# A change to a kernel

A Trainium2 kernel in raw Bass for eight cores. Each change is traced through the code before it is run; then its result is given, and at the end why.

## The inputs

From the reference program:

~~~python
kernel_name = 'mk_conv_preact_d4_conv_nhwc256_r4_4f69e1'
~~~

The reference program's inputs, by name, type and shape, before any split over the cores:

~~~text
x: float32 [2, 64, 64, 64]
L0_conv_kernel: float32 [3, 3, 2, 32, 64]
L0_conv_bias: float32 [64]
L1_conv_W: float32 [64, 64]
L2_conv_W: float32 [64, 64]
L3_conv_W_in: float32 [256, 64]
L3_conv_conv_w: float32 [128, 1, 4]
L3_conv_conv_b: float32 [128]
L3_conv_W_out: float32 [64, 128]
~~~

## The kernel

This version passes the check below. Parts that the changes do not touch are left out, as marked.

~~~python
from contextlib import ExitStack
import concourse.bass as bass
from concourse import mybir
F32 = mybir.dt.float32
F16 = mybir.dt.float16
U32 = mybir.dt.uint32
ALU = mybir.AluOpType
ACT = mybir.ActivationFunctionType
CORES = 8
B, IMG, C = 2, 64, 64
SHARES = CORES // B
T = IMG * IMG
HALVES = 2
HC = HALVES * C
HT = T // HALVES
HROWS = IMG // HALVES
QT = T // SHARES
SEAMS = SHARES
CTX = C // 2
LAYERS = 2
BANK = 512
CHUNKS = HT // BANK
TILES = T // 128
HTILES = HT // 128
DI = 128
TAPS = 4
GN_EPS = 1e-5
SIM_EPS = 1e-12
XN_SCALE = 256.0
P_SCALE = 2.0 ** 14
RELU_SCALE = P_SCALE ** 0.5 / XN_SCALE ** 2
T_SCALE = 16.0
EXPONENT = 0x7F800000
STEP_TILES = 4
GROUPS = T // BANK
PCOLS = STEP_TILES * BANK
COLUMNS = 2
def blocks_in_order():
    order = []
    for g in range(0, GROUPS, COLUMNS):
        own = range(g, g + COLUMNS)
        inner = [(a, q) for a in own for q in own if q <= a]
        if g:
            inner.sort(key=lambda block: block[0] == block[1])
        order += inner + [(a, q) for a in range(g + COLUMNS, GROUPS) for q in own]
    return order
BLOCKS = blocks_in_order()
STEPS = len(BLOCKS)
TURNED = [step for step, (a, g) in enumerate(BLOCKS) if a != g]
AHEAD = 2
TURN_LAG = 2
R_SLOTS, P_SLOTS, H_SLOTS, TURN_SLOTS = 2, 3, 3, 4
PAIRS = (0, 2)
Y_BANKS, Z_BANKS = (4, 5), (6, 7)
PARTIALS = [(g, a) for g in range(0, GROUPS, COLUMNS) for a in range(g + COLUMNS, GROUPS)]
def is_turned(step):
    return 0 <= step < STEPS and BLOCKS[step][0] != BLOCKS[step][1]
def turned_before(step):
    return sum(k < step for k in TURNED)
def partial_of(step):
    a, g = BLOCKS[step]
    first = g - g % COLUMNS
    return PARTIALS.index((first, a)) if a >= first + COLUMNS else None
def sum_order():
    order = []
    for step in range(STEPS + TURN_LAG):
        if is_turned(step - TURN_LAG):
            a, g = BLOCKS[step - TURN_LAG]
            n = partial_of(step - TURN_LAG)
            order.append(("turned", step - TURN_LAG, ("y", a) if n is None else ("z", n)))
        if step < STEPS:
            order.append(("direct", step, ("y", BLOCKS[step][1])))
    return order
SUMS = sum_order()
FIRST_SUM = {to: (kind, step) for kind, step, to in reversed(SUMS)}
LAST_SUM = {to: (kind, step) for kind, step, to in SUMS}
def emptied_after(to):
    kind, step = LAST_SUM[to]
    return min(step + (TURN_LAG if kind == "turned" else 0) + 1, STEPS - 1)
CROSSED = 2
NORMED = (slice(0, BANK), slice(BANK, 2 * BANK), slice(2 * BANK, HT))
SPREAD_BANKS = (4, 5)
VBATCH = 4
VALUE_BATCHES = HTILES // VBATCH
ROWS = BANK // IMG
LEAD = TAPS
STRIP_ROWS = HROWS + 2
TAP_ROWS = {0: 0, 2: CTX, 1: 2 * CTX}
CENTRE_ROW = 3 * CTX
NORM_PACK = 4
LAST_ROW = (HTILES // NORM_PACK - 1) * HALVES
CONST_WIDTHS = (128, HC, 128, LAST_ROW + 32, SEAMS)
START_WARM = 13
WARM_PRODUCTS = ((0, 11), (10, 3), (6, 8), (10, 12))
OWN = 4
PIECE = QT // OWN
def half_of(h):
    return slice(h * C, (h + 1) * C)
def chunk(n):
    return slice(n * BANK, (n + 1) * BANK)
def own_piece(n):
    return slice(n * PIECE, (n + 1) * PIECE)
def strip_part(n):
    return 0 if n == 0 else n * ROWS + 2, (n + 1) * ROWS + 2
STRIP_INNER = slice(1, IMG - 1)
STRIP_EDGES = (
    (slice(TAP_ROWS[0], TAP_ROWS[0] + CTX), slice(IMG - 1, IMG)),
    (slice(TAP_ROWS[2], TAP_ROWS[2] + CTX), slice(0, 1)),
    (slice(TAP_ROWS[1], CENTRE_ROW + CTX), slice(0, IMG, IMG - 1)),
)
class Chain:
    def __init__(self, eng, sem):
        self.eng, self.sem, self.n = eng, sem, 0
    def link(self, ins):
        self.n += 1
        ins.then_inc(self.sem, 1)
        self.eng.wait_ge(self.sem, self.n)
def build(nc, x, x_strips, constants, conv_k, conv_b, w1, w2, w_in, dw_w, dw_b, w_out, out):
    with ExitStack() as ctx:
        def sb(name, shape, dt=F32):
            return ctx.enter_context(nc.sbuf_tensor(name, shape, dt))
        def sem(name):
            return ctx.enter_context(nc.semaphore(name))
        X = sb("X", [HC, HT])
        Xn = sb("Xn", [HC, HT])
        Hn, Hsq = sb("Hn", [HC, HT]), sb("Hsq", [HC, HT])
        XS = sb("XS", [128, T], F16)
        XR = sb("XR", [128, T], F16)
        TS = sb("TS", [128, HALVES, HTILES, 2 * C], F16)
        consts = sb("consts", [128, sum(CONST_WIDTHS)])
        starts = [sum(CONST_WIDTHS[:i]) for i in range(len(CONST_WIDTHS))]
        ident, quad_mean, strip_mean, tile_rows, mask = (
            consts[:, a:a + n] for a, n in zip(starts, CONST_WIDTHS))
        ones = sb("ones", [128, 128])
        conv_w = sb("conv_w", [128, 3, C])
        conv_seam = sb("conv_seam", [128, 2, SEAMS, C])
        conv_bias = sb("conv_bias", [HC, 1])
        w_diag = sb("w_diag", [HC, LAYERS, HC])
        w_sq = sb("w_sq", [HC, LAYERS, HC])
        w_pow = sb("w_pow", [HC, LAYERS, HC])
        w_scaled = sb("w_scaled", [HC, LAYERS, HC])
        y_unscale = sb("y_unscale", [HC, LAYERS])
        w_in_nat = sb("w_in_nat", [DI, 2, C])
        w_out_nat = sb("w_out_nat", [C, DI])
        dw = sb("dw", [DI, TAPS])
        dw_bias = sb("dw_bias", [DI, 1])
        w_taps_nat = sb("w_taps_nat", [DI, TAPS, C])
        w_taps = sb("w_taps", [128, 2, DI])
        gate_abs = sb("gate_abs", [DI, C])
        gate_max = sb("gate_max", [DI, 1])
        gate_pow = sb("gate_pow", [DI, 1])
        gate_inv = sb("gate_inv", [DI, 1])
        gate_unscale = sb("gate_unscale", [DI, 1])
        gate_nat = sb("gate_nat", [DI, C])
        gate_t = sb("gate_t", [C, DI])
        gate_hi = sb("gate_hi", [2 * C, DI], F16)
        gate_lo = sb("gate_lo", [2 * C, DI], F16)
        w_outT = sb("w_outT", [DI, C])
        bn = sb("bn", [HC, CHUNKS, 6])
        mv = sb("mv", [HC, 2])
        gmean = sb("gmean", [HC, 1])
        dev2 = sb("dev2", [HC, 1])
        eps, unread = sb("eps", [HC, 1]), sb("unread", [HC, 1])
        gvar = sb("gvar", [HC, 1])
        gstd = sb("gstd", [HC, 1])
        rstd0 = sb("rstd0", [HC, 1])
        newton = sb("newton", [HC, 1])
        rhalf = sb("rhalf", [HC, 1])
        mhalf = sb("mhalf", [HC, 1])
        rstd = sb("rstd", [HC, 1])
        nshift = sb("nshift", [HC, 1])
        row_of = sb("row_of", [128, HTILES, HC])
        n2, nrm, nrt, inv = (sb(n, [128, 128]) for n in ("n2", "nrm", "nrt", "inv"))
        TW = sb("TW", [128, HALVES, HTILES, C])
        Rr = [sb(f"R{i}", [128, PCOLS])[:] for i in range(R_SLOTS)]
        Th = [sb(f"Th{i}", [128, PCOLS], F16)[:] for i in range(TURN_SLOTS)]
        Tl = [sb(f"Tl{i}", [128, PCOLS], F16)[:] for i in range(TURN_SLOTS)]
        Pp = [sb(f"P{i}", [128, PCOLS])[:] for i in range(P_SLOTS)]
        Ph = [sb(f"Ph{i}", [128, PCOLS], F16)[:] for i in range(H_SLOTS)]
        Pl = [sb(f"Pl{i}", [128, PCOLS], F16)[:] for i in range(H_SLOTS)]
        strips = sb("strips", [128, HALVES, STRIP_ROWS, IMG])
        strip = [strips[:, h] for h in range(HALVES)]
        seq = sb("seq", [2 * C, LEAD + QT])
        before = sb("before", [HC, TAPS - 1])
        Hs = sb("Hs", [2 * C, QT], F16)
        Su = [Xn[:, own_piece(n)] for n in range(OWN)]
        Sz = [Xn[:, own_piece(OWN + n)] for n in range(OWN)]
        Yg = [Hsq[:, own_piece(n)] for n in range(OWN)]
        PS = ctx.enter_context(nc.psum_tensor("PS", [128, 8, BANK], F32))
        def value_sums(v):
            return PS[:, v, :].rearrange("p (k h d) -> p h k d", h=HALVES, d=C)
        consts_loaded, conv_w_loaded, sim_w_loaded, ssm_w_loaded = (
            sem(n) for n in ("consts_loaded", "conv_w_loaded", "sim_w_loaded", "ssm_w_loaded"))
        x_loaded = [sem(f"x_loaded{n}") for n in range(CHUNKS)]
        strip_loaded = [sem(f"strip_loaded{n}") for n in range(CHUNKS)]
        row_of_zeroed, rows_of_ready = sem("row_of_zeroed"), sem("rows_of_ready")
        ones_ready, zeros_ready, seam_w_ready = sem("ones_ready"), sem("zeros_ready"), sem("seam_w_ready")
        dve_step, epi_step = sem("dve_step"), sem("epi_step")
        wsq_ready, wnorm_ready, wstd_in, wstd_ready, wscaled_ready = (
            sem(n) for n in ("wsq_ready", "wnorm_ready", "wstd_in", "wstd_ready", "wscaled_ready"))
        wgate_ready, gate_lo_ready = sem("wgate_ready"), sem("gate_lo_ready")
        wtaps_ready, wtapsT_ready, w_last_ready = sem("wtaps_ready"), sem("wtapsT_ready"), sem("w_last_ready")
        stats_ready, gmean_ready, dev2_ready, gvar_ready, std_ready, norm_ready = (
            sem(n) for n in ("stats_ready", "gmean_ready", "dev2_ready", "gvar_ready", "std_ready", "norm_ready"))
        strip_dve_ready, strip_act_ready, conv_ready, x_updated = (
            sem(n) for n in ("strip_dve_ready", "strip_act_ready", "conv_ready", "x_updated"))
        h_ready, hsq_ready, hsq_last_ready, n2_ready, n2max_ready, nrm_ready, inv_ready = (
            sem(n) for n in ("h_ready", "hsq_ready", "hsq_last_ready", "n2_ready", "n2max_ready", "nrm_ready", "inv_ready"))
        bc_ready, xn_ready = sem("bc_ready"), sem("xn_ready")
# ... lines 210 to 213 left out
        t_ready, thi_ready, tlo_ready = sem("t_ready"), sem("thi_ready"), sem("tlo_ready")
        s_ready, relu_done, sq_done, ph_done, pl_ready, pv_done, turned_used, x_added, y_used, z_used, tw_ready = (
            sem(n) for n in ("s_ready", "relu_done", "sq_done", "ph_done", "pl_ready", "pv_done", "turned_used", "x_added",
                             "y_used", "z_used", "tw_ready"))
        turned = [sem(f"turned{i}") for i in range(TURN_SLOTS)]
        def nth_turned(layer, step):
            return layer * len(TURNED) + turned_before(step)
        def wait_turned(eng, n):
            eng.wait_ge(turned[n % TURN_SLOTS], 32 * (n // TURN_SLOTS + 1))
        def wait_weights_used(eng, layer, step):
            if is_turned(step):
                eng.wait_ge(pl_ready, nth_turned(layer, step) + 1)
            else:
                eng.wait_ge(pv_done, layer * STEPS + step + 1)
        def wait_summed(eng, layer, to):
            kind, step = LAST_SUM[to]
            if kind == "turned":
                eng.wait_ge(turned_used, nth_turned(layer, step) + 1)
            else:
                eng.wait_ge(pv_done, layer * STEPS + step + 1)
        before_normed, before_ready, seq_first_ready, seq_second_ready, h_hi_ready, h_lo_ready = (
            sem(n) for n in ("before_normed", "before_ready", "seq_first_ready", "seq_second_ready", "h_hi_ready",
# ... lines 236 to 238 left out
        ZEROS = 5
        CONV_LOADS = 7
        block = ctx.enter_context(nc.Block())
        @block.sync
        def _(sp):
# ... lines 244 to 268 left out
            for layer in range(LAYERS):
# ... lines 270 to 275 left out
                for step in TURNED:
                    n = nth_turned(layer, step)
                    slot = n % TURN_SLOTS
                    if n >= TURN_SLOTS:
                        sp.wait_ge(turned_used, n - TURN_SLOTS + 1)
                    for part_ready, part, to in ((ph_done, Ph, Th), (pl_ready, Pl, Tl)):
                        sp.wait_ge(part_ready, n + 1)
                        sp.dma_start_transpose(to[slot].rearrange("p (k r) -> p k r", r=128),
                                               part[n % H_SLOTS]).then_inc(turned[slot], 16)
            for n in range(OWN):
                sp.wait_ge(x_final, n + 1)
# ... lines 287 to 327 left out
        def _(act):
            def group_std(done):
                act.wait_ge(gmean_ready, done)
                nc.scalar.activation(dev2[:], PS[:, 6, 0:1], ACT.Square, bias=mv[:, 0:1], scale=-1.0).then_inc(dev2_ready, 1)
                act.wait_ge(gvar_ready, done)
                nc.scalar.activation(gstd[:], PS[:, 4, 0:1], ACT.Sqrt, bias=eps[:]).then_inc(std_ready, 1)
# ... lines 334 to 344 left out
            for layer in range(LAYERS):
# ... lines 346 to 369 left out
                def relu(step):
                    at = layer * STEPS + step
                    if at >= R_SLOTS:
                        act.wait_ge(sq_done, at - R_SLOTS + 1)
                    for e in range(2):
                        bank = PAIRS[(at * 2 + e) % len(PAIRS)]
                        act.wait_ge(s_ready, at * 2 + e + 1)
                        nc.scalar.activation(Rr[at % R_SLOTS][:, e * 2 * BANK:(e + 1) * 2 * BANK],
                                             PS[:, bank:bank + 2, :].rearrange("p z n -> p (z n)"),
                                             ACT.Relu, scale=RELU_SCALE).then_inc(relu_done, 1)
                def square(step):
                    at = layer * STEPS + step
                    act.wait_ge(relu_done, at * 2 + 2)
                    if at >= P_SLOTS:
                        wait_weights_used(act, *divmod(at - P_SLOTS, STEPS))
                    nc.scalar.activation(Pp[at % P_SLOTS], Rr[at % R_SLOTS], ACT.Square).then_inc(sq_done, 1)
                relu(0)
                for step in range(STEPS):
                    if step + 1 < STEPS:
                        relu(step + 1)
                    square(step)
# ... lines 391 to 403 left out
        def _(dve):
# ... lines 405 to 414 left out
            def group_norm(done, mean_column=0):
                nc.vector.bn_aggr(mv[:], bn[:].rearrange("p n s -> p (n s)")).then_inc(stats_ready, 1)
                dve.wait_ge(dev2_ready, done)
                nc.vector.tensor_copy(gmean[:], PS[:, 6, mean_column:mean_column + 1])
                dve.wait_ge(std_ready, done)
                nc.vector.reciprocal(rstd0[:], gstd[:])
                link(nc.vector.tensor_scalar(gvar[:], PS[:, 4, 0:1], GN_EPS, None, ALU.add))
                nc.vector.scalar_tensor_tensor(out=newton[:], in0=rstd0[:], scalar=rstd0[:, 0:1], in1=gvar[:],
                                               op0=ALU.mult, op1=ALU.mult)
                nc.vector.tensor_scalar(rhalf[:], rstd0[:], -0.5, None, ALU.mult)
                link(nc.vector.scalar_tensor_tensor(out=mhalf[:], in0=gmean[:], scalar=0.5, in1=rstd0[:],
                                                    op0=ALU.mult, op1=ALU.mult))
                nc.vector.scalar_tensor_tensor(out=rstd[:], in0=newton[:], scalar=-3.0, in1=rhalf[:],
                                               op0=ALU.add, op1=ALU.mult)
                nc.vector.scalar_tensor_tensor(out=nshift[:], in0=newton[:], scalar=-3.0, in1=mhalf[:],
                                               op0=ALU.add, op1=ALU.mult).then_inc(norm_ready, 1)
            def normalised(out_, in_, rows):
                return nc.vector.tensor_scalar(out_, in_, gmean[rows, 0:1], rstd[rows, 0:1], ALU.subtract, ALU.mult)
            group_norm(1, mean_column=1)
            dve.wait_ge(norm_ready, 1)
# ... lines 435 to 443 left out
            def scale_value_weights():
                flat = "p l n -> p (l n)"
                dve.wait_ge(wnorm_ready, 1)
                nc.vector.tensor_scalar(w_pow[:].rearrange(flat), PS[:, 4, 0:LAYERS * HC], 1e-30, None,
                                        ALU.max).then_inc(wstd_in, 1)
                dve.wait_ge(wstd_ready, 1)
                bits = w_pow[:].rearrange(flat).bitcast(U32)
                link(nc.vector.tensor_scalar(bits, bits, EXPONENT, None, ALU.bitwise_and))
                mirrored = w_sq[:].rearrange(flat).bitcast(U32)
                link(nc.vector.tensor_scalar(mirrored, bits, EXPONENT, None, ALU.bitwise_xor))
                nc.vector.scalar_tensor_tensor(out=w_scaled[:], in0=w_diag[:], scalar=T_SCALE / 2, in1=w_sq[:],
                                               op0=ALU.mult, op1=ALU.mult).then_inc(wscaled_ready, 1)
            def output_scales():
                dve.wait_ge(wscaled_ready, 1)
                for l in range(LAYERS):
                    ins = nc.vector.scalar_tensor_tensor(out=w_sq[:, l, :], in0=w_pow[:, l, :],
                                                         scalar=1.0 / (T_SCALE * P_SCALE), in1=ident,
                                                         op0=ALU.mult, op1=ALU.mult)
                link(ins)
                link(nc.vector.tensor_reduce(out=y_unscale[:], in_=w_sq[:], axis=mybir.AxisListType.X, op=ALU.add))
            def last_weights():
                dve.wait_ge(ssm_w_loaded, 16 * 4)
                for i in range(TAPS):
                    ins = nc.vector.tensor_scalar(w_taps_nat[:, i, :], w_in_nat[:, 0, :], dw[:, TAPS - 1 - i:TAPS - i], None,
                                                  ALU.mult)
                ins.then_inc(wtaps_ready, 1)
                gate = w_in_nat[:, 1, :]
                link(nc.vector.scalar_tensor_tensor(out=gate_abs[:], in0=gate, scalar=-1.0, in1=gate, op0=ALU.mult,
                                                    op1=ALU.max))
                link(nc.vector.tensor_reduce(out=gate_max[:], in_=gate_abs[:], axis=mybir.AxisListType.X, op=ALU.max))
                link(nc.vector.tensor_scalar(gate_pow[:], gate_max[:], 1e-30, None, ALU.max))
                bits = gate_pow[:].bitcast(U32)
                link(nc.vector.tensor_scalar(bits, bits, EXPONENT, None, ALU.bitwise_and))
                link(nc.vector.reciprocal(gate_inv[:], gate_pow[:]))
                nc.vector.tensor_scalar(gate_unscale[:], gate_pow[:], 1.0 / (T_SCALE * XN_SCALE), None, ALU.mult)
                nc.vector.tensor_scalar(gate_nat[:], gate, gate_inv[:, 0:1], T_SCALE, ALU.mult, ALU.mult).then_inc(
                    wgate_ready, 1)
            def split_gate():
                dve.wait_ge(w_last_ready, 1)
                for half in (half_of(0), half_of(1)):
                    nc.vector.tensor_tensor(gate_lo[half, :], gate_t[:], gate_hi[0:C, :], ALU.subtract).then_inc(
                        gate_lo_ready, 1)
            dve.wait_ge(conv_w_loaded, 16 * CONV_LOADS)
            for n in range(CHUNKS):
                dve.wait_ge(conv_ready, n + 1)
                nc.vector.scalar_tensor_tensor(out=X[:, chunk(n)], in0=PS[:, n, :], scalar=conv_bias[:, 0:1],
                                               in1=X[:, chunk(n)], op0=ALU.add, op1=ALU.add).then_inc(x_updated, 1)
                dve.wait_ge(x_updated, n + 1)
                ins = nc.vector.bn_stats(bn[:, n, :], X[:, chunk(n)])
                if n == 0:
                    scale_value_weights()
            link(ins)
            added = 0
            for layer in range(LAYERS):
                group_norm(layer + 2)
                dve.wait_ge(norm_ready, layer + 2)
                for cols in NORMED:
                    normalised(Hn[:, cols], X[:, cols], slice(0, HC)).then_inc(h_ready, 1)
                dve.wait_ge(h_ready, (layer + 1) * len(NORMED))
                last = chunk(CHUNKS - 1)
                nc.vector.tensor_tensor(Hsq[:, last], Hn[:, last], Hn[:, last], ALU.mult).then_inc(hsq_last_ready, 1)
                dve.wait_ge(n2_ready, layer + 1)
                nc.vector.tensor_scalar(n2[:], PS[:, 7, 0:128], SIM_EPS, None, ALU.max).then_inc(n2max_ready, 1)
                dve.wait_ge(nrm_ready, layer + 1)
                link(nc.vector.reciprocal(nrm[:], nrm[:]))
                link(nc.vector.scalar_tensor_tensor(out=nrt[:], in0=nrm[:], scalar=-0.5 * XN_SCALE, in1=nrm[:],
                                                    op0=ALU.mult, op1=ALU.mult))
                link(nc.vector.tensor_tensor(nrt[:], nrt[:], n2[:], ALU.mult))
                nc.vector.scalar_tensor_tensor(out=inv[:], in0=nrt[:], scalar=1.5 * XN_SCALE, in1=nrm[:],
                                               op0=ALU.add, op1=ALU.mult).then_inc(inv_ready, 1)
                def value_parts(half):
                    dve.wait_ge(tw_ready, (layer + 1) * VALUE_BATCHES)
                    nc.vector.tensor_copy(TS[:, half, :, 0:C], TW[:, half]).then_inc(thi_ready, 1)
                    dve.wait_ge(thi_ready, layer * HALVES + half + 1)
                    nc.vector.tensor_tensor(TS[:, half, :, C:2 * C], TW[:, half], TS[:, half, :, 0:C],
                                            ALU.subtract).then_inc(tlo_ready, 1)
                def unit_vectors(i):
                    dve.wait_ge(bc_ready, layer * CHUNKS + i + 1)
                    cols = chunk(i)
                    nc.vector.tensor_tensor(Xn[:, cols], PS[:, SPREAD_BANKS[i % 2], :], Hn[:, cols], ALU.mult).then_inc(
                        xn_ready, 1)
                def unit_vectors_lo(i):
                    rows, cols = half_of(0), chunk(i)
                    dve.wait_ge(hi_ready[0], layer * CHUNKS + i + 1)
                    nc.vector.tensor_tensor(XR[rows, cols], Xn[rows, cols], XS[rows, cols], ALU.subtract).then_inc(
                        lo_ready[0], 1)
                    dve.wait_ge(lo_ready[0], layer * CHUNKS + i + 1)
                    nc.vector.tensor_copy(XS[C:HC, cols], XR[rows, cols]).then_inc(lo_crossed, 1)
                for i in range(CROSSED):
                    unit_vectors(i)
                for i in range(CROSSED):
                    unit_vectors_lo(i)
                for i in range(CROSSED, CHUNKS):
                    unit_vectors(i)
                    rows, cols = half_of(0), chunk(i)
                    dve.wait_ge(xn_ready, layer * CHUNKS + i + 1)
                    nc.vector.tensor_copy(XS[rows, cols], Xn[rows, cols]).then_inc(hi_ready[0], 1)
                    dve.wait_ge(hi_ready[0], layer * CHUNKS + i + 1)
                    nc.vector.tensor_copy(XR[C:HC, cols], XS[rows, cols])
                    unit_vectors_lo(i)
                def part_hi(step):
                    at, n = layer * STEPS + step, nth_turned(layer, step)
                    dve.wait_ge(sq_done, at + 1)
                    if n >= H_SLOTS:
                        before_layer, before_n = divmod(n - H_SLOTS, len(TURNED))
                        dve.wait_ge(pv_done, before_layer * STEPS + TURNED[before_n] + 1)
                        wait_turned(dve, n - H_SLOTS)
                    nc.vector.tensor_copy(Ph[n % H_SLOTS], Pp[at % P_SLOTS]).then_inc(ph_done, 1)
                def part_lo(step):
                    at, n = layer * STEPS + step, nth_turned(layer, step)
                    dve.wait_ge(ph_done, n + 1)
                    nc.vector.tensor_tensor(Pl[n % H_SLOTS], Pp[at % P_SLOTS], Ph[n % H_SLOTS],
                                            ALU.subtract).then_inc(pl_ready, 1)
                def add_to_image(group, bank, freed, part):
                    nonlocal added
                    rows, cols = half_of(group // CHUNKS), chunk(group % CHUNKS)
                    dve.wait_ge(x_added, added)
                    ins = nc.vector.scalar_tensor_tensor(
                        out=X[rows, cols], in0=PS[part * C:(part + 1) * C, bank, :],
                        scalar=y_unscale[rows, layer:layer + 1], in1=X[rows, cols], op0=ALU.mult, op1=ALU.add)
                    ins.then_inc(x_added, 1)
                    added += 1
                    if part:
                        dve.wait_ge(x_added, added)
                        dve.sem_inc(freed, 1)
                def add_sums(group):
                    wait_summed(dve, layer, ("y", group))
                    for part in range(2):
                        add_to_image(group, Y_BANKS[group % len(Y_BANKS)], y_used, part)
                def add_partial(n):
                    wait_summed(dve, layer, ("z", n))
                    for part in range(2):
                        add_to_image(PARTIALS[n][1], Z_BANKS[n % len(Z_BANKS)], z_used, part)
                def statistics(n):
                    return nc.vector.bn_stats(bn[:, n, :], X[:, chunk(n)])
                for step in range(STEPS):
                    if is_turned(step):
                        part_hi(step)
                        part_lo(step)
                    if step == 0:
                        value_parts(0)
                    if step == 4:
                        value_parts(1)
                    if (layer, step) == (0, 6):
                        output_scales()
                    if (layer, step) == (0, 16):
                        last_weights()
                    if (layer, step) == (1, 6):
                        split_gate()
                    for n in range(len(PARTIALS)):
                        if emptied_after(("z", n)) == step:
                            add_partial(n)
                    for group in range(GROUPS):
                        if emptied_after(("y", group)) == step:
                            add_sums(group)
                            if group >= CHUNKS:
                                dve.wait_ge(x_added, added)
                                ins = statistics(group - CHUNKS)
                link(ins)
            group_norm(LAYERS + 2)
            dve.wait_ge(norm_ready, LAYERS + 2)
            own = half_of(0)
            for n in range(OWN):
                at = LEAD - 1 + n * PIECE
                normalised(seq[0:C, at:at + PIECE], X[own, own_piece(n)], own).then_inc(seq_first_ready, 1)
            for n in range(OWN):
                tokens = seq[0:C, LEAD - 1 + n * PIECE:LEAD - 1 + (n + 1) * PIECE]
                dve.wait_ge(seq_first_ready, n + 1)
                nc.vector.tensor_scalar(Hs[0:C, own_piece(n)], tokens, XN_SCALE, None, ALU.mult).then_inc(h_hi_ready, 1)
                dve.wait_ge(h_hi_ready, n + 1)
                nc.vector.scalar_tensor_tensor(out=Hs[C:2 * C, own_piece(n)], in0=tokens, scalar=XN_SCALE,
                                               in1=Hs[0:C, own_piece(n)], op0=ALU.mult, op1=ALU.subtract).then_inc(
                    h_lo_ready, 1)
            def into_image(n):
                dve.wait_ge(o_ready, n + 1)
                nc.vector.tensor_tensor(X[own, own_piece(n)], PS[0:C, 4 + n, 0:PIECE], X[own, own_piece(n)],
                                        ALU.add).then_inc(x_final, 1)
            for n in range(OWN):
                dve.wait_ge(silu_done, n + 1)
                nc.vector.scalar_tensor_tensor(out=Yg[n], in0=Su[n], scalar=4.0, in1=Sz[n],
                                               op0=ALU.mult, op1=ALU.mult).then_inc(gated_ready, 1)
                if n >= 1:
                    into_image(n - 1)
            into_image(OWN - 1)
        @block.tensor
        def _(pe):
            mm = nc.tensor.matmul
            def keep_warm(products):
                for _ in range(products):
                    mm(PS[:, 7, 0:128], ones[:], ones[:], start=True, stop=True)
            def group_means(done, means=quad_mean):
                keep_warm(WARM_PRODUCTS[done - 1][0])
                pe.wait_ge(stats_ready, done)
                ins = mm(PS[:, 6, 0:1], quad_mean, mv[:, 0:1], start=True, stop=True)
                if means is not quad_mean:
                    ins = mm(PS[:, 6, 1:2], means, mv[:, 0:1], start=True, stop=True)
                ins.then_inc(gmean_ready, 1)
                mm(PS[:, 4, 0:1], means, mv[:, 1:2], start=True, stop=False)
                pe.wait_ge(dev2_ready, done)
                mm(PS[:, 4, 0:1], means, dev2[:], start=False, stop=True).then_inc(gvar_ready, 1)
                keep_warm(WARM_PRODUCTS[done - 1][1])
            pe.wait_ge(ones_ready, 1)
            keep_warm(START_WARM)
            pe.wait_ge(consts_loaded, 16)
            group_means(1, strip_mean)
            pe.wait_ge(conv_w_loaded, 16 * CONV_LOADS)
            pe.wait_ge(zeros_ready, ZEROS)
            for n in range(CHUNKS):
                pe.wait_ge(strip_dve_ready, n + 1)
                pe.wait_ge(strip_act_ready, n + 1)
                seam_above = n % 2 == 0
                seam_ky, full_ky = (0, 2) if seam_above else (2, 0)
                beside = slice(0, IMG) if seam_above else slice(BANK - IMG, BANK)
                rest = slice(IMG, BANK) if seam_above else slice(0, BANK - IMG)
                def operand(h, ky, cols):
                    first = n * ROWS + ky + cols.start // IMG
                    return strip[h][:, first:first + (cols.stop - cols.start) // IMG, :].rearrange("p r w -> p (r w)")
                for h in range(HALVES):
                    mm(PS[half_of(h), n, :], conv_w[:, 1, :], operand(h, 1, slice(0, BANK)), start=True, stop=False)
                for h in range(HALVES):
                    mm(PS[half_of(h), n, rest], conv_w[:, seam_ky, :], operand(h, seam_ky, rest), start=False, stop=False)
                pe.wait_ge(seam_w_ready, 2 * SEAMS)
                for h in range(HALVES):
                    seam = (h * CHUNKS + n + 1) // 2 % SEAMS
                    mm(PS[half_of(h), n, beside], conv_seam[:, 0 if seam_above else 1, seam, :],
                       operand(h, seam_ky, beside), start=False, stop=False)
                for h in range(HALVES):
                    ins = mm(PS[half_of(h), n, :], conv_w[:, full_ky, :], operand(h, full_ky, slice(0, BANK)), start=False,
                             stop=True)
                ins.then_inc(conv_ready, 1)
                if n == 0:
                    pe.wait_ge(wsq_ready, 1)
                    mm(PS[:, 4, 0:LAYERS * HC], ones[:], w_sq[:].rearrange("p l n -> p (l n)"), start=True,
                       stop=True).then_inc(wnorm_ready, 1)
            def transpose_last_weights():
                pe.wait_ge(wtaps_ready, 1)
                for s in range(2):
                    nc.tensor.transpose(PS[:, 3, s * DI:(s + 1) * DI],
                                        w_taps_nat[:, 2 * s:2 * s + 2, :].rearrange("d t c -> d (t c)"), ident)
                pe.wait_ge(wgate_ready, 1)
                nc.tensor.transpose(PS[0:C, 3, 2 * DI:3 * DI], gate_nat[:], ident)
                nc.tensor.transpose(PS[:, 3, 3 * DI:3 * DI + C], w_out_nat[:], ident[0:C, 0:C]).then_inc(
                    wtapsT_ready, 1)
            for layer in range(LAYERS):
                if layer == 1:
                    transpose_last_weights()
                group_means(layer + 2)
                def values(v):
                    for i in range(VBATCH):
                        k = v * VBATCH + i
                        ins = mm(PS[:, v, i * HC:(i + 1) * HC],
                                 Hn[:, k * 128:(k + 1) * 128], w_scaled[:, layer, :], start=True, stop=True)
                    ins.then_inc(t_ready, 1)
                def spread(i):
                    if i >= 2:
                        pe.wait_ge(xn_ready, layer * CHUNKS + i - 1)
                    for k in range(STEP_TILES):
                        ins = mm(PS[:, SPREAD_BANKS[i % 2], k * 128:(k + 1) * 128], row_of[:, i * STEP_TILES + k, :], inv[:],
                                 start=True, stop=True)
                    ins.then_inc(bc_ready, 1)
                if layer == 0:
                    pe.wait_ge(rows_of_ready, HTILES // NORM_PACK)
                if layer == 0:
                    pe.wait_ge(wscaled_ready, 1)
                pe.wait_ge(h_ready, layer * len(NORMED) + 1)
                values(0)
                for n in range(CHUNKS):
                    if n < CHUNKS - 1:
                        pe.wait_ge(hsq_ready, layer * (CHUNKS - 1) + n + 1)
                    else:
                        pe.wait_ge(hsq_last_ready, layer + 1)
                    for k in range(n * HTILES // CHUNKS, (n + 1) * HTILES // CHUNKS):
                        at = LAST_ROW - k // NORM_PACK * HALVES
                        rows = slice(k % NORM_PACK * 32, (k % NORM_PACK + 1) * 32)
                        ins = mm(PS[rows, 7, 0:128], tile_rows[:, at:at + 32], Hsq[:, k * 128:(k + 1) * 128],
                                 start=(k < NORM_PACK), stop=(k >= HTILES - NORM_PACK))
                ins.then_inc(n2_ready, 1)
                pe.wait_ge(h_ready, (layer + 1) * len(NORMED))
                for v in range(1, VALUE_BATCHES):
                    if layer == 1 and v == VALUE_BATCHES - 1:
                        pe.wait_ge(w_last_ready, 1)
                    values(v)
                pe.wait_ge(inv_ready, layer + 1)
                for i in range(CHUNKS):
                    spread(i)
                def similarities(step):
                    a, g = BLOCKS[step]
                    queries, at = chunk(g), layer * STEPS + step
                    if a >= CHUNKS:
                        pe.wait_ge(moved1[a - CHUNKS], (layer + 1) * 32)
                    else:
                        if a < CROSSED:
                            pe.wait_ge(hi_crossed, layer * CROSSED + a + 1)
                        pe.wait_ge(lo_crossed, layer * CHUNKS + a + 1)
                    for jj in range(STEP_TILES):
                        pair = at * 2 + jj // 2
                        bank = PAIRS[pair % len(PAIRS)] + jj % 2
                        if jj % 2 == 0 and step * 2 + jj // 2 >= len(PAIRS):
                            pe.wait_ge(relu_done, pair - len(PAIRS) + 1)
                        if step == 0:
                            pe.wait_ge(tw_ready, layer * VALUE_BATCHES + jj + 1)
# ... lines 745 to 748 left out
                        if jj % 2 == 1:
                            ins.then_inc(s_ready, 1)
                def values_of(group, tile):
                    return divmod(group * STEP_TILES + tile, HTILES)
                def wait_bank(kind, step, to):
                    if FIRST_SUM[to] != (kind, step):
                        return
                    if to[0] == "z":
                        n = layer * len(PARTIALS) + to[1]
                        if n >= len(Z_BANKS):
                            pe.wait_ge(z_used, n - len(Z_BANKS) + 1)
                    else:
                        n = layer * GROUPS + to[1]
                        if n >= len(Y_BANKS):
                            pe.wait_ge(y_used, n - len(Y_BANKS) + 1)
                def weighted_sums(step):
                    a, g = BLOCKS[step]
                    n, to = nth_turned(layer, step), ("y", g)
                    pe.wait_ge(pl_ready, n + 1)
                    pe.wait_ge(tlo_ready, layer * HALVES + a // CHUNKS + 1)
                    wait_bank("direct", step, to)
                    first, last = FIRST_SUM[to] == ("direct", step), LAST_SUM[to] == ("direct", step)
                    for jj in range(STEP_TILES):
                        half, tile = values_of(a, jj)
                        for part in (Ph, Pl):
                            ins = mm(PS[:, Y_BANKS[g % len(Y_BANKS)], :], TS[:, half, tile, :],
                                     part[n % H_SLOTS][:, jj * BANK:(jj + 1) * BANK],
                                     start=(first and jj == 0 and part is Ph),
                                     stop=(last and jj == STEP_TILES - 1 and part is Pl))
                    ins.then_inc(pv_done, 1)
                def whole_weighted_sums(step):
                    a, g = BLOCKS[step]
                    at, to = layer * STEPS + step, ("y", g)
                    pe.wait_ge(sq_done, at + 1)
                    if step == 0:
                        pe.wait_ge(xn_ready, (layer + 1) * CHUNKS)
                    wait_bank("direct", step, to)
                    first, last = FIRST_SUM[to] == ("direct", step), LAST_SUM[to] == ("direct", step)
                    for jj in range(STEP_TILES):
                        half, tile = values_of(a, jj)
                        ins = mm(PS[half_of(jj % 2), Y_BANKS[g % len(Y_BANKS)], :], TW[:, half, tile, :],
                                 Pp[at % P_SLOTS][:, jj * BANK:(jj + 1) * BANK], start=(first and jj < 2),
                                 stop=(last and jj >= STEP_TILES - 2))
                    ins.then_inc(pv_done, 1)
                def turned_sums(step):
                    a, g = BLOCKS[step]
                    n, partial = nth_turned(layer, step), partial_of(step)
                    to = ("y", a) if partial is None else ("z", partial)
                    bank = Y_BANKS[a % len(Y_BANKS)] if partial is None else Z_BANKS[partial % len(Z_BANKS)]
                    wait_turned(pe, n)
                    wait_bank("turned", step, to)
                    first, last = FIRST_SUM[to] == ("turned", step), LAST_SUM[to] == ("turned", step)
                    for b in range(STEP_TILES):
                        half, tile = values_of(g, b)
                        for part in (Th, Tl):
                            keys = part[n % TURN_SLOTS].rearrange("p (j b r) -> p b j r", j=STEP_TILES, r=128)[:, b]
                            ins = mm(PS[:, bank, :].rearrange("p (j r) -> p j r", r=128), TS[:, half, tile, :], keys,
                                     start=(first and b == 0 and part is Th),
                                     stop=(last and b == STEP_TILES - 1 and part is Tl))
                    ins.then_inc(turned_used, 1)
                for step in range(STEPS + TURN_LAG):
                    for similar in range(0 if step == 0 else step + AHEAD, min(step + AHEAD + 1, STEPS)):
                        similarities(similar)
                    if is_turned(step - TURN_LAG):
                        turned_sums(step - TURN_LAG)
                    if step < STEPS:
                        if is_turned(step):
                            weighted_sums(step)
                        else:
                            whole_weighted_sums(step)
                pe.wait_ge(z_used, (layer + 1) * len(PARTIALS))
            group_means(LAYERS + 2)
            pe.wait_ge(w_last_ready, 1)
            pe.wait_ge(gate_lo_ready, 2)
            pe.wait_ge(before_ready, 2)
            def out_product(n):
                pe.wait_ge(gated_ready, n + 1)
                mm(PS[0:C, 4 + n, 0:PIECE], w_outT[:], Yg[n], start=True, stop=True).then_inc(o_ready, 1)
# ... lines 827 to 840 left out
_WEIGHTS = ['L0_conv_kernel', 'L0_conv_bias', 'L1_conv_W', 'L2_conv_W', 'L3_conv_W_in', 'L3_conv_conv_w',
            'L3_conv_conv_b', 'L3_conv_W_out']
def kernel(**inputs):
# ... lines 844 to 849 left out
    weights = {f"in_{name}_dram": _np.ascontiguousarray(inputs[name]) for name in _WEIGHTS}
    group_of = _np.arange(HC) % C // 2
    strip_group = _np.concatenate([_np.arange(CTX)] * 3 + [_np.arange(CTX, C)]) // 2
    fixed = [_np.eye(128, dtype=x.dtype)]
    fixed += [((group_of[:, None] == to[None, :]) / 4).astype(x.dtype) for to in (group_of, strip_group)]
    fixed += [(_np.arange(HC)[:, None] // C + LAST_ROW == _np.arange(LAST_ROW + 32)[None, :]).astype(x.dtype)]
    cores = []
    for core in range(CORES):
        b, q = divmod(core, SHARES)
        turned = _np.roll(x[b], -q * turn, axis=0)
        rows = turned.reshape(HALVES, HT, C).transpose(0, 2, 1).reshape(HC, HT)
        strips = _np.zeros((128, HALVES, STRIP_ROWS, IMG), dtype=x.dtype)
        for h in range(HALVES):
            near = _np.take(turned, range(h * HROWS - 1, (h + 1) * HROWS + 1), axis=0, mode="wrap").transpose(2, 0, 1)
            strips[TAP_ROWS[0]:TAP_ROWS[0] + CTX, h, :, 1:] = near[:CTX, :, :-1]
            strips[TAP_ROWS[1]:TAP_ROWS[1] + CTX, h] = near[:CTX]
# ... lines 866 to 868 left out
        seams[:, (SHARES - q) % SHARES] = 0.0
        cores.append({"in_x_dram": _np.ascontiguousarray(rows), "in_strips_dram": strips,
                      "in_constants_dram": _np.concatenate(fixed + [seams], axis=1), **weights})
    nc = _bacc.Bacc("TRN2", target_bir_lowering=False, num_devices=CORES)
    args = [nc.dram_tensor(name, a.shape, _mybir.dt.from_np(a.dtype), kind="ExternalInput").ap()
            for name, a in cores[0].items()]
    args.append(nc.dram_tensor("out_0_dram", (C, QT), _mybir.dt.float32, kind="ExternalOutput").ap())
    build(nc, *args)
    r = _run(nc, cores, core_ids=list(range(CORES)))
    quarters = _np.stack([r.results[core]["out_0_dram"] for core in range(CORES)])
    return _np.ascontiguousarray(quarters.transpose(0, 2, 1)).reshape(x.shape)
~~~

## The check

Each version is built for the chip and then run in the instruction-level simulator with its race detector on. The run must end, and the outputs must be finite and agree with the reference within bounds. A version can fail by a data race, a semaphore race, a deadlock, NaN or inf, wrong values, a read of memory that it has not written, or a refusal by the build. The simulator fills memory that was never written with NaN and refuses most reads of bytes that still belong to an earlier tile.

## Change 1, to the kernel above

~~~diff
--- before.py
+++ after.py
@@ -34,7 +34,7 @@
 STEP_TILES = 4
 GROUPS = T // BANK
 PCOLS = STEP_TILES * BANK
-COLUMNS = 2
+COLUMNS = 1
 def blocks_in_order():
     order = []
     for g in range(0, GROUPS, COLUMNS):
@@ -50,8 +50,8 @@
 AHEAD = 2
 TURN_LAG = 2
 R_SLOTS, P_SLOTS, H_SLOTS, TURN_SLOTS = 2, 3, 3, 4
-PAIRS = (0, 2)
-Y_BANKS, Z_BANKS = (4, 5), (6, 7)
+PAIRS = (0, 2, 6)
+Y_BANKS, Z_BANKS = (4,), (5,)
 PARTIALS = [(g, a) for g in range(0, GROUPS, COLUMNS) for a in range(g + COLUMNS, GROUPS)]
 def is_turned(step):
     return 0 <= step < STEPS and BLOCKS[step][0] != BLOCKS[step][1]
~~~

### Trace

1. The diff, in order.
 - `COLUMNS = 1`: alters `blocks_in_order`, hence `BLOCKS`, `TURNED`, `PARTIALS`, `partial_of` and the first/last sum tables.
 - `PAIRS = (0, 2, 6)`: similarity scores rotate over three bank pairs, 0-1, 2-3 and 6-7. This touches `s_ready` and `relu_done`.
 - `Y_BANKS, Z_BANKS = (4,), (5,)`: one direct bank and one partial bank. This touches the `y_used` and `z_used` waits and the bank picks in the sums and the DVE additions.

2. Order by hand. `GROUPS` = 4096/512 = 8. Each column g gives (g,g), then (g+1,g) to (7,g), so `STEPS` = 8+7+...+1 = 36. Column 0 holds steps 0-7, column 1 holds 8-14, and column 5 holds 30 (5,5), 31 (6,5), 32 (7,5). Column 6 holds 33 (6,6), 34 (7,6), and column 7 holds 35 (7,7). `TURNED` has 28 entries. `PARTIALS` has 28 pairs in the same order, and every turned step satisfies `a >= first + COLUMNS`, so all turned sums go to z, one per partial.

3. Do the scores in banks 6 and 7 meet earlier users? Step 1 with jj=0 is pair 2, and `step * 2 + jj // 2 >= len(PAIRS)` is 2 >= 3, so there is no `relu_done` wait. Bank 7 was read by DVE into `n2`, which precedes `inv_ready`, and PE has waited on that. Bank 6 was read by ACT for `dev2` and by DVE for `gmean`, both before `norm_ready` and `h_ready`. Pair 3 returns to bank 0 and waits `relu_done` >= 1. Layer 1 starts at pair 72, and 72 % 3 = 0. The layer's final ReLUs precede `sq_done`, on which `whole_weighted_sums(35)` waits, before `keep_warm` writes bank 7. The rotation closes. The score operand lines (745 to 748) are left out.

4. Do spread banks 4 and 5 collide with the sums? `whole_weighted_sums(0)` has `pe.wait_ge(xn_ready, (layer + 1) * CHUNKS)`, so the DVE reads are over. For the next norm, `stats_ready` follows DVE's last additions out of bank 4. No conflict here.

5. Accumulation in the single y bank: step 0 sets `start` for jj 0 and 1, on partitions 0-63 and 64-127, and then adds. By the Trainium skill's PSUM page, `first_mm` clears the bank over the quadrants written, so the two starts touch different quadrants. z is in bank 5, which is separate. The sums are sound.

6. Does the single z bank stall in a middle trip? Take turned step 3 (partial 2). PE runs `turned_sums(3)` in iteration 5, and DVE empties it at `emptied_after` = 3+2+1 = 6. `turned_sums(4)` in PE iteration 6 waits `z_used` >= 3. DVE's iteration 6 needs `sq_done` for step 6. ACT issues `relu(7)` before `square(6)`, and PE has already issued `similarities(7)` in iteration 5. `part_hi(6)` waits for the transposed turned index 5-3 = 2, whose DMA needs no slot release. That trip advances.

7. Column boundary: y0's last sum is step 7, emptied at DVE step 8. There DVE first adds step 5's partial, whose `turned_used` came from PE iteration 7, and then runs `add_sums(0)`, which needs `pv_done` for step 7. PE's `whole_weighted_sums(8)` waits `y_used` >= 1. Both sides get what they need.

8. The last trips, where `min(..., STEPS - 1)` clamps. The partial of step 32 (n=26) gives 35. The partial of step 34 (n=27) gives min(37,35) = 35. y6 has last sum (direct, 34), so min(35,35) = 35. y7 also gives 35. DVE iteration 35 runs the `PARTIALS` loop wholly before the groups loop, so its order is z26, z27, y6, y7.

9. Can z27 be added then? `wait_summed` waits `turned_used` >= `nth_turned(0,34) + 1` = 28. That increment comes from `turned_sums(34)`, issued by PE in iteration 36. Iteration 35 comes first on PE, with `whole_weighted_sums(35)`. `FIRST_SUM[("y",7)]` is (direct, 35), so `wait_bank` runs with n = 7 and issues `pe.wait_ge(y_used, 7 - 1 + 1)` = 7. Before DVE iteration 35 only y0 to y5 are freed, so `y_used` is 6.

10. The seventh `y_used` comes from `add_sums(6)`, which stands behind `add_partial(27)` in DVE's stream. Thus DVE waits on `turned_used` 28 behind PE's wait for `y_used` 7, and PE's wait is behind DVE's wait. No other engine increments either semaphore in the printed lines. With two y banks, the group 7 wait was for `y_used` 6, which broke this cycle.

11. Weighing: the cycle in layer 0 is fixed by program order and counts, independent of timing. The bank 6/7 reuse and earlier z and y handoffs raise no earlier fault. The forecast is a deadlock at step 35 of layer 0, PE against DVE.

Verdict before the run: it deadlocks (chance of passing: 3 in 100).

### Result

The version read memory that it had not written, or went out of bounds.

~~~text
RuntimeError: Attempt to read data for sbuf tensor y_unscale (id: 22) accessed memory that's uninitialized
~~~

## Trying a fix

The message says that `y_unscale` was read before any write. `output_scales()` alone writes it, at `(layer, step) == (0, 6)`. `COLUMNS = 1` makes step 1 the only sum of partial 0, so `emptied_after(("z", 0))` is 1+2+1 = 4, and `add_partial(0)` multiplies by `y_unscale` at DVE step 4. With two columns the first z bank was emptied at step 7. The scales must therefore exist by step 4; DVE is the reader, so moving the call suffices. The cycle of steps 8 to 10 is a second fault that this one hid: z27 stands before y6. A repair can add y6 before z27, but the statistics of group 7 must stay after z26, z27 and y7, because they need all three. Taking each group's partials just before its own sum supplies both orders.

~~~diff
--- before.py
+++ after.py
@@ -585,5 +585,5 @@
                     if step == 4:
                         value_parts(1)
-                    if (layer, step) == (0, 6):
+                    if (layer, step) == (0, 4):
                         output_scales()
                     if (layer, step) == (0, 16):
@@ -591,8 +591,8 @@
                     if (layer, step) == (1, 6):
                         split_gate()
-                    for n in range(len(PARTIALS)):
-                        if emptied_after(("z", n)) == step:
-                            add_partial(n)
                     for group in range(GROUPS):
+                        for n in range(len(PARTIALS)):
+                            if PARTIALS[n][1] == group and emptied_after(("z", n)) == step:
+                                add_partial(n)
                         if emptied_after(("y", group)) == step:
                             add_sums(group)
~~~

The linked reduction now precedes the first addition. At step 35 DVE takes y6, z26, z27, y7: y6 needs only `pv_done` of step 34, and its release lets `whole_weighted_sums(35)` and then `turned_sums(34)` run. At column boundaries y may precede z, but both sums come from the previous PE iteration, so no new cycle appears, and z counts stay in order. The remaining risk lies in left-out waits tied to the old bank pairs or step order. Chance of passing: 85 in 100.

The patched version passed the check.

The run confirms the patched version as a whole (not run on a chip). The patch cures the read: the reduce, linked, now ends before `add_partial(0)`. It keeps every line of the change and gives up only the two steps by which `output_scales()` could stand later. No run tested the regrouped loops alone, nor showed the deadlock, so the need for that hunk rests on the count.

## Why change 1 failed

The rule that decides the case comes from the message and the stated check: memory must be written before it is read. The order comes from the code. Before the change, the first addition stood one step behind the call pinned to step 6.

The second fault, shown by no run, has its own rule: an engine may not wait for a count that needs an increment standing later in its own stream.

A chip would be harmed by the first fault too. `X` would gain the sums times whatever bytes `y_unscale` held, and no printed line takes that addition back (not run).

The trace in hindsight. The forecast was wrong about the fault reported. The counts in step 6 are right, but it started at a middle trip and followed only banks and semaphores. No step visited partial 0 or asked who writes the other operand of the addition, `scalar=y_unscale[rows, layer:layer + 1]`. Step 11's "raise no earlier fault" is false: the addition of partial 0 at DVE step 4 fails long before step 35. The printed `if (layer, step) == (0, 6):` against `emptied_after(("z", 0))` would have shown it.

The recount supports the deadlock of steps 8 to 10. It lies behind the fault reported, and no version that has it alone was run.

To carry over. When a change to the block order makes results ready sooner, recompute the first step that consumes them. Compare it with every setup call pinned to a literal step number, such as `(0, 6)`, whose output that consumer reads.
